# A change to a kernel

A Trainium2 kernel in raw Bass. Each change is traced through the code before it is run; then its result is given, and at the end why.

## The inputs

The reference program's inputs, by name, type and shape:

~~~text
x: float32 [8, 256, 256]
ctx_1024: float32 [8, 77, 256]
L0_attn_W_qkv: float32 [256, 768]
L0_attn_W_proj: float32 [256, 256]
L0_attn_b_proj: float32 [256]
L0_xattn_wq: float32 [256, 256]
L0_xattn_bq: float32 [256]
L0_xattn_wk: float32 [256, 256]
L0_xattn_bk: float32 [256]
L0_xattn_wv: float32 [256, 256]
L0_xattn_bv: float32 [256]
L0_xattn_wo: float32 [256, 256]
L0_xattn_bo: float32 [256]
L0_ffn_Wg: float32 [8, 256]
L0_ffn_W1: float32 [8, 682, 256]
L0_ffn_W2: float32 [8, 682, 256]
L0_ffn_W3: float32 [8, 256, 682]
L1_attn_ln_gamma: float32 [256]
L1_attn_ln_beta: float32 [256]
L1_attn_Wq: float32 [256, 1024]
L1_attn_Wk: float32 [256, 1024]
L1_attn_Wv: float32 [256, 1024]
L1_attn_Wo: float32 [1024, 256]
L1_xattn_Wv: float32 [16, 16]
L1_xattn_Wk: float32 [16, 16]
L1_xattn_Wq: float32 [16, 16]
L1_xattn_Wo: float32 [256, 256]
L1_xattn_bo: float32 [256]
L1_ffn_Wr: float32 [8, 256]
L1_ffn_W1: float32 [8, 1024, 256]
L1_ffn_b1: float32 [8, 1024]
L1_ffn_W2: float32 [8, 256, 1024]
L1_ffn_b2: float32 [8, 256]
~~~

## The kernel

This version passes the check below. Parts that the changes do not touch are left out, as marked.

~~~python
import math
from contextlib import ExitStack
import concourse.bass as bass
from concourse import mybir
P = 128
ALU = mybir.AluOpType
ACT = mybir.ActivationFunctionType
AX = mybir.AxisListType
F32 = mybir.dt.float32
BF16 = mybir.dt.bfloat16
I32 = mybir.dt.int32
U32 = mybir.dt.uint32
B, S, D = 8, 256, 256
# ... lines 14 to 30 left out
def attention_crossed(nc, name, env, q_scale, wq, wk, wv, wo, bq, bk, bv, bo, w_landed, route, other_loads, experts):
# ... lines 32 to 35 left out
    DH, GROUPS, CHUNKS, HALVES = 16, 4, 2, 2
    BANKS = 7
    PITCH = 144
    units = B * CHUNKS
# ... lines 40 to 47 left out
    def part(u):
        return u // CHUNKS, u % CHUNKS
# ... lines 50 to 78 left out
    with ExitStack() as stack:
# ... lines 80 to 85 left out
        ring = stack.enter_context(nc.psum_tensor(f"{name}_ps", [P, BANKS, 512], F32))
# ... lines 87 to 92 left out
        k_bias, k_top = sb("k_bias", [P, CHUNKS, HALVES]), sb("k_top", [P, CHUNKS, HALVES])
        bv_wide = sb("bv_wide", [P, DT, P]) if bv is not None else None
        q_raw = [sb(f"q_raw{i}", [P, CHUNKS, S]) for i in range(2)]
        q_m = [sb(f"q_m{i}", [P, CHUNKS, HALVES, S]) for i in range(2)]
        k_s, k_m = sb("k_s", [P, CHUNKS, B, HALVES, SC]), sb("k_m", [P, CHUNKS, B, HALVES, SC])
# ... lines 98 to 100 left out
        rsum, o_t = sb("rsum", [P, S]), sb("o_t", [P, CHUNKS, S])
# ... lines 102 to 128 left out
        expert_banks = dict(x=p_banks[0], h=p_banks[1:] + [of_last["m", units - 1]], y=of_last["o", B - 2])
        experts["place_banks"](ring, expert_banks)
# ... lines 131 to 163 left out
        def expert_bank_free(eng, which, c=0):
# ... lines 165 to 173 left out
        with nc.Block() as block:
            @block.sync
            def _(eng):
                other_loads(eng)
                for b in range(B):
# ... lines 179 to 181 left out
                    if b == SNAPSHOT + 1:
                        for par in range(2):
                            eng.wait_ge(scattered[par], ((SNAPSHOT - par) // 2 + 1) * 64)
                        experts["load_early"](eng)
                for sc in scattered:
                    eng.wait_ge(sc, B // 2 * 64)
                experts["sync"](eng)
            @block.vector
            def _(eng):
# ... lines 191 to 231 left out
                def last_sums():
                    eng.wait_ge(values_done, units)
                    for q in range(QT_N):
                        cols = slice(q * P, (q + 1) * P)
                        linked(eng.reciprocal(rsum[:, cols], ps_o[:, S + q * P:S + (q + 1) * P]))
                        eng.tensor_tensor(o_t[:, CHUNKS - 1, cols], ps_o[:, cols], rsum[:, cols], ALU.mult).then_inc(last_out, 1)
# ... lines 238 to 251 left out
                def choose(b):
# ... lines 253 to 264 left out
                    for k in range(TOP):
                        ins = eng.tensor_tensor(chosen[:, k, :, :], route["experts"][:, :].unsqueeze(1).to_broadcast([P, QT_N, EXPERTS]),
# ... lines 267 to 287 left out
                for w in range(HALVES):
                    for c in range(CHUNKS):
# ... lines 290 to 292 left out
                        else:
                            eng.tensor_tensor(k_bias[:, c, w:w + 1], bk[:, c:c + 1], half_mask[:, w:w + 1], ALU.mult).then_inc(built, 1)
                            eng.wait_ge(built, (w * CHUNKS + c) * 2 + 1)
# ... lines 296 to 308 left out
                for u in range(units):
# ... lines 310 to 315 left out
                    if c == 0:
                        if b + 2 < B:
                            norm(b + 2)
                        if b >= 3:
                            slots(b - 3)
                            if b - 3 == SNAPSHOT:
                                experts["snapshot"](eng)
# ... lines 323 to 332 left out
                x = experts["vector_parts"](eng)
# ... lines 334 to 337 left out
                for c in range(1, experts["chunks"]):
# ... lines 339 to 349 left out
                for c in range(2, experts["chunks"]):
# ... lines 351 to 357 left out
                for n in range(2, len(EARLY)):
                    for c in range(experts["chunks"]):
# ... lines 360 to 367 left out
            def _(eng):
# ... lines 369 to 385 left out
                def take(t):
# ... lines 387 to 409 left out
                    elif t[0] == "q":
# ... lines 411 to 414 left out
                        else:
                            for c in range(CHUNKS):
# ... lines 417 to 424 left out
                    elif t[0] == "v":
                        b = t[1]
                        eng.wait_ge(cleared, 4)
                        if b >= 2:
                            eng.wait_ge(values_done, CHUNKS * (b - 1))
# ... lines 430 to 443 left out
                    eng.activation(prob[u % 2][0:SC, r, :], bank("p", u, r)[0:SC, :], ACT.Exp).then_inc(exp_done, 1)
                for s, v in w_landed:
                    eng.wait_ge(s, v)
                for t in FIRST:
                    if t[0] == "c":
                        take(t)
                norm(0)
                eng.wait_ge(built, 9)
                for t in FIRST:
                    if t[0] != "c":
                        take(t)
                norm(1)
                for t in REST:
                    take(t)
                for u in range(units):
                    b, c = part(u)
                    for t in of(START, u) + mid(u):
                        take(t)
                    for r in range(GROUPS):
                        exponential(u, r)
                    for t in of(END, u):
                        take(t)
                    if c == 0 and b + 2 < B:
                        norm(b + 2)
                    if c == 1 and b >= 1 and b - 1 < B - 2:
                        route_norm(b - 1)
                x = experts["scalar_parts"](eng)
                x["start"]()
                x["rows_out"](0)
                x["hidden"](0, 0)
                route_norm(B - 2)
                for c in range(1, experts["chunks"]):
                    x["hidden"](0, c)
                take(("r0", B - 2))
                x["rows_out"](1)
                take(("r1", B - 2))
                route_norm(B - 1)
                x["hidden"](1, 0)
                take(("r0", B - 1))
                take(("r2", B - 2))
                x["hidden"](1, 1)
                take(("r1", B - 1))
                for c in range(2, experts["chunks"]):
                    x["hidden"](1, c)
                x["rows_out"](2)
                take(("r2", B - 1))
                for n in range(2, len(EARLY)):
                    for c in range(experts["chunks"]):
                        x["hidden"](n, c)
                    if n + 1 < len(EARLY):
                        x["rows_out"](n + 1)
                x["rest"]()
            @block.gpsimd
            def _(eng):
                n_linked = [0]
                def linked(ins):
                    n_linked[0] += 1
                    ins.then_inc(link_g, 1)
                    eng.wait_ge(link_g, n_linked[0])
                def spread(b, mean_var, eps_added, by, scaled, out, ready, done):
                    eng.wait_ge(ready, b + 1)
                    linked(eng.tensor_tensor(eps_added[:, :], mean_var[:, :, 1], eps[:, 0:QT_N], ALU.add))
                    linked(eng.tensor_tensor(by[:, b % 2, :], eps_added[:, :], neg_half[:, 0:QT_N], ALU.pow))
                    linked(eng.tensor_tensor(scaled[:, :], mean_var[:, :, 0], by[:, b % 2, :], ALU.mult))
                    eng.tensor_scalar(out[:, b % 2, :], scaled[:, :], -1.0, None, ALU.mult).then_inc(done, 1)
                def norm(b):
                    spread(b, mv, veps, rstd, offset, shift_by, var_done, rstd_done)
                def route_norm(b):
                    spread(b, r_mv, r_veps, r_rstd, r_offset, r_shift_by, r_var_done, r_rstd_done)
                def bias(b):
                    xb = X[:, b * QT_N:(b + 1) * QT_N, :]
                    eng.wait_ge(xn_done, b + 1)
                    eng.tensor_tensor(xb, xb, bo[:, :].unsqueeze(1).to_broadcast([P, QT_N, D]), ALU.add).then_inc(biased, 1)
                def odds_of(b):
                    eng.wait_ge(apart_done, b + 1)
                    eng.wait_ge(slot_done, b)
                    eng.tensor_tensor(odds[:, :], env["e"][:, 0:QT_N], apart[:, :], ALU.pow).then_inc(odds_done, 1)
                def send(b, tiles=range(QT_N)):
                    par = b % 2
                    eng.wait_ge(slot_done, b + 1)
# ... lines 524 to 529 stand in the diff
                                                   xr[:, par, q, :], None).then_inc(scattered[par], 16)
                for i in range(2):
                    eng.memset(tops[i][:, :, :], 0.0).then_inc(cleared, 1)
                norm(0)
                for i in range(2):
                    eng.memset(v_s[i][:, :, :], 0.0).then_inc(cleared, 1)
                norm(1)
                for s, v in w_landed:
                    eng.wait_ge(s, v)
                if bv is not None:
                    eng.wait_ge(bias_out, 1)
                for u in range(units):
                    b, c = part(u)
                    if c == 0:
                        if b + 2 < B:
                            norm(b + 2)
                        if b >= 3:
                            send(b - 3)
                    else:
                        bias(b)
                        if b >= 1:
                            route_norm(b - 1)
                x = experts["pool_parts"](eng)
                send(B - 3)
                x["start"]()
                route_norm(B - 1)
                odds_of(B - 2)
                x["add"](0)
                send(B - 2, [0])
                odds_of(B - 1)
                send(B - 2, [1])
                send(B - 1)
                for n in range(1, len(EARLY)):
                    x["add"](n)
                x["rest"]()
            @block.tensor
            def _(eng):
                for s, v in w_landed:
                    eng.wait_ge(s, v)
                if turn_ctx:
                    eng.wait_ge(*route["ctx_landed"])
                def make(t):
                    out = bank(*t)
                    wait_free(eng, *t)
                    if t[0] == "c":
                        b0, b1, n = batches_of(t)
                        for d in range(DT):
                            for b in range(b0, b1):
                                o = (d * n + b - b0) * SC
                                ins = eng.transpose(out[:, o:o + SC], ctx_in[0:SC, b, d * P:(d + 1) * P], ident[0:SC, 0:SC])
                    elif t[0] == "b":
                        eng.wait_ge(built, 10)
                        for d in range(DT):
                            ins = eng.matmul(out[:, 0:D], bv_wide[:, d, :], wo[:, d, :], start=(d == 0), stop=(d == DT - 1))
                    elif t[0] == "k":
                        b0, b1, n = batches_of(t)
                        if turn_ctx:
                            wait_out(eng, "c", t[2])
                        for d in range(DT):
                            ins = eng.matmul(out[:, 0:n * SC], wk[:, d, t[1] * P:(t[1] + 1) * P], ct[:, d, b0:b1, :].rearrange("p b k -> p (b k)"),
                                             start=(d == 0), stop=(d == DT - 1))
                    elif t[0] == "v":
                        if turn_ctx and t[1] == 0:
                            wait_out(eng, "c", 2)
                        for d in range(DT):
                            ins = eng.matmul(out[0:SC, 0:D], ct[:, d, t[1], :], wv[:, d, :], start=(d == 0), stop=(d == DT - 1))
                    elif t[0] == "x":
                        eng.wait_ge(xn_done, t[1] + 1)
                        for d in range(DT):
                            for q in range(QT_N):
                                ins = eng.transpose(out[:, d * S + q * P:d * S + (q + 1) * P], xn[:, q, d * P:(d + 1) * P], ident[:, :])
                    elif t[0] == "q":
                        wait_out(eng, "x", t[1])
                        for c in range(CHUNKS):
                            for d in range(DT):
                                ins = eng.matmul(out[:, c * S:(c + 1) * S], wq[:, d, c * P:(c + 1) * P], xt[:, d, :], start=(d == 0), stop=(d == DT - 1))
                    elif t[0] == "o":
                        last = t[1] == B - 1
                        eng.wait_ge(o_out, CHUNKS * (t[1] + 1) - last)
                        for q in range(QT_N):
                            if last:
                                eng.wait_ge(last_out, q + 1)
                            for c in range(CHUNKS):
# ... lines 613 to 684 left out
                for u in range(units):
                    c = u % CHUNKS
# ... lines 687 to 700 left out
                x = experts["tensor_parts"](eng)
                chunks = experts["chunks"]
# ... lines 703 to 708 left out
                for c in range(1, chunks):
# ... lines 710 to 722 left out
                for c in range(2, chunks):
# ... lines 724 to 727 left out
                for n in range(2, len(EARLY)):
                    for c in range(chunks):
# ... lines 730 to 734 left out
        nc.clear_and_free_semaphores(used + experts["sems"])
        nc.all_engine_barrier()
def attention_banded(nc, name, env, q_scale, wq, wk, wv, wo, bo, x_landed, qk_landed, rest_landed, prologue, other_loads, epilogue):
    X, ident, neg_half, eps = env["X"], env["ident"], env["neg_half"], env["eps"]
    consts = prologue["consts"]
    DH, GROUPS, UNITS = 16, 4, 4
# ... lines 741 to 763 left out
    with ExitStack() as stack:
# ... lines 765 to 770 left out
        ring = [stack.enter_context(nc.psum_tensor(f"{name}_ps{i}", [P, 512], F32)) for i in range(BANKS)]
# ... lines 772 to 1093 left out
def attention_quads(nc, name, env, wq, wk, wv, wo, affine, q_scale, w_landed, x_back):
    X, ident, neg_half, eps = env["X"], env["ident"], env["neg_half"], env["eps"]
    gamma, beta = affine
    DH = 64
# ... lines 1098 to 1406 left out
                            make(*e)
                values(B - 1, STEPS - 1)
                for q in range(QT_N):
                    projection(B - 1, q)
        nc.clear_and_free_semaphores(used)
        nc.all_engine_barrier()
MAX_BLOCKS = TILES * TOP + EXPERTS
ROWS = TABLE_BLOCKS * P
LISTED = MAX_BLOCKS + 2
def expert_weights(nc, stack, name, columns, tiles, wa, wd, b1=None, b2=None):
    def sb(n, shape):
        return stack.enter_context(nc.sbuf_tensor(f"{name}_{n}", shape, F32))
    w = dict(up=[sb(f"w_up{i}", [P, DT, columns]) for i in range(2)],
             down=[sb(f"w_down{i}", [P, tiles, D]) for i in range(2)],
             b_up=[sb(f"b_up{i}", [P, tiles]) for i in range(2)] if b1 is not None else None,
             b_down=[sb(f"b_down{i}", [P, D]) for i in range(2)] if b1 is not None else None,
             landed=[nc.alloc_semaphore(f"{name}_weights{i}") for i in range(2)], loads=4 if b1 is not None else 2)
    def load(eng, e, par):
        landed = w["landed"][par]
        def one(d):
            return d[bass.ds(e, 1)].rearrange("a r c -> (a r) c")
        eng.dma_start(w["up"][par][:, :, :], one(wa).rearrange("(c p) h -> p c h", p=P)).then_inc(landed, 16)
        eng.dma_start(w["down"][par][:, :, :], one(wd).rearrange("(k p) d -> p k d", p=P)).then_inc(landed, 16)
        if b1 is not None:
            eng.dma_start(w["b_up"][par][:, :], one(b1)).then_inc(landed, 16)
            eng.dma_start(w["b_down"][par][:, :], b2[bass.ds(e, 1), :].to_broadcast([P, D])).then_inc(landed, 16)
    w["load"] = load
    return w
def block_list(nc, stack, name, env, route):
    def tb(n, shape, dt=F32):
        return stack.enter_context(nc.sbuf_tensor(f"{name}_{n}", shape, dt))
    blocks_i = tb("blocks_i", [P, EXPERTS], I32)
    base_i = tb("base_i", [P, EXPERTS + 1], I32)
    list_i = tb("list_i", [P, LISTED], I32)
    tokens = tb("tokens", [P, EXPERTS])
    blocks_f = tb("blocks_f", [P, EXPERTS])
    cum_f = tb("cum_f", [P, EXPERTS + 1])
    past = tb("past", [P, LISTED, EXPERTS - 1])
    list_f = tb("list_f", [P, LISTED])
    done = tb("done", [P, EXPERTS + 1])
    link_v, made = nc.alloc_semaphore(f"{name}_link_v"), nc.alloc_semaphore(f"{name}_made")
    n_early = max(i for _, i in EARLY) + 1
    def snapshot(eng):
        for k, (e, i) in enumerate(EARLY):
            eng.tensor_scalar(full[:, k:k + 1], route["taken"][:, e:e + 1], float((e * REGION + i + 1) * P), None, ALU.is_ge)
    full = tb("full", [P, len(EARLY)])
    def compute(eng):
        n = [0]
        def linked(ins):
            n[0] += 1
            ins.then_inc(link_v, 1)
            eng.wait_ge(link_v, n[0])
        eng.memset(done[:, :], 0.0)
        linked(eng.tensor_tensor(tokens[:, :], route["taken"][:, :], env["regions"][:, :], ALU.subtract))
        linked(eng.tensor_reduce(done[:, 0:len(EARLY) // n_early], full[:, :].rearrange("p (e i) -> p e i", i=n_early), AX.X, ALU.add))
        linked(eng.tensor_scalar(blocks_i[:, :], tokens[:, :], float(P - 1), None, ALU.add))
        linked(eng.tensor_scalar(blocks_i[:, :], blocks_i[:, :], 7, None, ALU.logical_shift_right))
        linked(eng.tensor_copy(blocks_f[:, :], blocks_i[:, :]))
        linked(eng.tensor_tensor(blocks_f[:, :], blocks_f[:, :], done[:, 0:EXPERTS], ALU.subtract))
        linked(eng.tensor_scalar(blocks_f[:, :], blocks_f[:, :], 1.0, None, ALU.max))
        eng.tensor_copy(blocks_i[:, :], blocks_f[:, :])
        linked(eng.memset(cum_f[:, :], 0.0))
        linked(eng.tensor_tensor_scan(cum_f[:, 1:EXPERTS + 1], env["ones"][:, 0:EXPERTS], blocks_f[:, :], 0.0,
                                      ALU.mult, ALU.add))
        eng.tensor_copy(base_i[:, :], cum_f[:, :])
        linked(eng.tensor_scalar(blocks_f[:, :], blocks_f[:, :], -1.0, float(REGION), ALU.mult, ALU.add))
        linked(eng.tensor_tensor(blocks_f[:, :], blocks_f[:, :], done[:, 1:EXPERTS + 1], ALU.add))
        linked(eng.tensor_tensor(blocks_f[:, :], blocks_f[:, :], done[:, 0:EXPERTS], ALU.subtract))
        shape = [P, LISTED, EXPERTS - 1]
        linked(eng.tensor_tensor(past[:, :, :], env["numbers"][:, 0:LISTED].unsqueeze(2).to_broadcast(shape),
                                 cum_f[:, 1:EXPERTS].unsqueeze(1).to_broadcast(shape), ALU.is_ge))
        linked(eng.tensor_tensor(past[:, :, :], past[:, :, :],
                                 blocks_f[:, 0:EXPERTS - 1].unsqueeze(1).to_broadcast(shape), ALU.mult))
        linked(eng.tensor_reduce(list_f[:, :], past[:, :, :], AX.X, ALU.add))
        linked(eng.tensor_scalar(list_f[:, :], list_f[:, :], done[:, 0:1], None, ALU.add))
        eng.tensor_scalar(done[:, 0:EXPERTS], done[:, 0:EXPERTS], float(-P), None, ALU.mult).then_inc(link_v, 1)
        n[0] += 1
        eng.tensor_tensor(list_i[:, :], list_f[:, :], env["numbers"][:, 0:LISTED], ALU.add).then_inc(made, 1)
        eng.wait_ge(link_v, n[0])
        linked(eng.tensor_tensor(route["taken"][:, :], route["taken"][:, :], done[:, 0:EXPERTS], ALU.add))
# ... lines 1487 to 1493 stand in the diff
GATED_COLUMNS = (2 * GATED_FULL + 1) * P
GATED_TILES = GATED_FULL + 1
PLAIN_TILES = 8
def moe(nc, inner, name, env, gated, weights, listed, route=None, afterwards=None):
    ident = env["ident"]
    CHUNKS = 3 if gated else 4
    n_w = weights["loads"]
    E = len(EARLY)
    used = list(listed["sems"])
    def sem(n):
        used.append(nc.alloc_semaphore(f"{name}_{n}"))
        return used[-1]
    def up_products(c):
        if not gated:
            return [(k * P, (2 * c + k) * P) for k in range(2)]
        if c < 2:
            return [(k * P, (2 * c + k) * P) for k in range(2)] + [((2 + k) * P, (GATED_FULL + 2 * c + k) * P) for k in range(2)]
        return [(0, 4 * P), (P, 2 * GATED_FULL * P), (2 * P, (GATED_FULL + 4) * P)]
    def tb(n, shape, dt=F32):
        return inner.enter_context(nc.sbuf_tensor(f"{name}_{n}", shape, dt))
    table = route["table"]
    blocks_i, base_i, list_i = listed["blocks"], listed["base"], listed["list"]
    rows_landed, y_stored = sem("rows_landed"), sem("y_stored")
    banks = {}
    def place_banks(ring, where):
        banks.update(h=[ring[:, i, :] for i in where["h"]], y=ring[:, where["y"], :], x=ring[:, where["x"], :])
    w_up, w_down, b_up, b_down = (weights[k] for k in ("up", "down", "b_up", "b_down"))
    weights_landed = weights["landed"]
    rows = tb("rows", [P, ROW])
    spare = env["ctx_in"][:, :, :].rearrange("p b d -> p (b d)")
    early_rows = [spare[:, n * ROW:(n + 1) * ROW] for n in range(E)]
    early_landed = sem("early_landed")
    about = tb("about", [P, ROW - D])
    from_end, token = tb("from_end", [P, 1]), tb("token", [P, 1], I32)
    parts, gate = tb("parts", [P, TOP]), tb("gate", [P, 1])
    plain_y = None if gated else tb("plain_y", [P, D])
    turn, carried = tb("turn", [P, 1]), sem("carried")
    about_taken, linked_v = sem("about_taken"), sem("linked_v")
    rows_t = tb("rows_t", [P, DT, P])
    mid = spare[:, E * ROW:E * ROW + CHUNKS * 2 * P].rearrange("p (c s) -> p c s", c=CHUNKS) if gated else None
    hid = tb("hid", [P, CHUNKS, 2 * P])
    y = tb("y", [P, D])
    rows_turned, rows_ready = sem("rows_turned"), sem("rows_ready")
    up_done, mid_done, hid_done = sem("up"), sem("mid"), sem("hid")
    down_done, y_done = sem("down"), sem("y")
    cleared, through = sem("cleared"), sem("through")
    def experts_loop(eng, body, after=None):
        def experts(pair):
            for par in range(2):
                e = pair * 2 + par
                count_e = eng.value_load(blocks_i[0:1, bass.ds(e, 1)], min_val=1, max_val=TILES)
                base_e = eng.value_load(base_i[0:1, bass.ds(e, 1)], min_val=0, max_val=MAX_BLOCKS)
                with eng.Fori(0, count_e) as i:
                    n = nc.s_assert_within(base_e + i, 0, MAX_BLOCKS - 1, skip_runtime_bounds_check_because=
                                           "the experts' block counts sum to MAX_BLOCKS at most")
                    body(n, par, pair, e * REGION + i, e)
                if after and pair is not last:
                    after(e, par)
        last = EXPERTS // 2 - 1
        with eng.Fori(0, last if after else last + 1) as pair:
            experts(pair)
        if after:
            experts(last)
    def load_early(eng):
        for n, (e, i) in enumerate(EARLY):
            first = (e * REGION + i) * P
            eng.dma_start(early_rows[n][:, :], table[first:first + P, :]).then_inc(early_landed, 16)
    def sync(eng):
        eng.wait_ge(listed["made"], 1)
        def load(n):
            at = eng.value_load(list_i[0:1, bass.ds(n, 1)], min_val=0, max_val=TABLE_BLOCKS - 1)
            eng.dma_start(rows[:, :], table[bass.ds(at * P, P), :]).then_inc(rows_landed, 16)
        load(0)
        eng.wait_ge(rows_turned, count(1, E, 0))
        eng.wait_ge(about_taken, count(1, E, 0))
        load(1)
        def body(n, par, pair, place, e):
            eng.wait_ge(rows_turned, count(1, n + E + 1, 0))
            eng.wait_ge(about_taken, count(1, n + E + 1, 0))
            load(n + 2)
            eng.wait_ge(y_done, count(1, n + E, 0))
            eng.sem_inc(through, 1)
        experts_loop(eng, body, after=lambda e, par: weights["load"](eng, e + 2, par))
        last = eng.value_load(base_i[0:1, EXPERTS:EXPERTS + 1], min_val=EXPERTS, max_val=MAX_BLOCKS)
        eng.wait_ge(rows_landed, (last + 2) * 16)
        eng.sem_inc(through, 1)
        if afterwards:
            eng.wait_ge(y_stored, (last + E + 1) * 16)
            eng.sem_inc(through, 1)
            afterwards(eng)
    def pool_parts(eng):
# ... lines 1585 to 1597 left out
        def rest():
            eng.wait_ge(listed["made"], 1)
            experts_loop(eng, lambda n, par, pair, place, e: add(n + E))
            last = eng.value_load(base_i[0:1, EXPERTS:EXPERTS + 1], min_val=EXPERTS, max_val=MAX_BLOCKS)
            eng.wait_ge(y_stored, (last + E + 1) * 16)
            carry(last + E)
        return dict(start=start, add=add, rest=rest)
    def tensor_parts(eng):
        ps_h, ps_y, ps_x = banks["h"], banks["y"], banks["x"]
        def start():
            for s, n in ((rows_turned, 1), (up_done, CHUNKS), (down_done, 1)):
# ... lines 1609 to 1614 left out
        def turn_early(n):
            eng.wait_ge(early_landed, E * 16)
            turn(n, early_rows[n])
        def turn_rows(n):
            eng.wait_ge(rows_landed, (n + 1) * 16)
            turn(n + E, rows)
        def up(n, par, c):
            eng.wait_ge(hid_done, count(CHUNKS, n - 1, c))
# ... lines 1623 to 1627 left out
        def down(n, par, c):
            eng.wait_ge(hid_done, count(CHUNKS, n, c))
            if c == 0:
                eng.wait_ge(y_done, count(1, n - 1, 0))
            for k in range(2):
                ins = eng.matmul(ps_y[:, 0:D], hid[:, c, k * P:(k + 1) * P], w_down[par][:, 2 * c + k, :],
                                 start=(c == 0 and k == 0), stop=(c == CHUNKS - 1 and k == 1))
            if c == CHUNKS - 1:
# ... lines 1636 to 1641 left out
        def down_early(n):
            if gated and n == 0:
                eng.wait_ge(cleared, 1)
            for c in range(CHUNKS):
                down(n, EARLY[n][0] % 2, c)
        def body(n, par, pair, place, e):
            eng.wait_ge(weights_landed[par], (pair + 1) * (16 * n_w))
            eng.wait_ge(rows_ready, count(1, n + E, 0))
            for c in range(CHUNKS):
                up(n + E, par, c)
            turn_rows(n + 1)
            for c in range(CHUNKS):
                down(n + E, par, c)
        def rest():
            turn_rows(0)
            eng.wait_ge(listed["made"], 1)
            experts_loop(eng, body)
        return dict(start=start, turn=turn_early, up=up_early, down=down_early, rest=rest)
    def scalar_parts(eng):
        ps_h, ps_x = banks["h"], banks["x"]
        def start():
            eng.preload_act_table(ACT.Silu if gated else ACT.Gelu)
            eng.sem_inc(rows_ready, 1)
            eng.sem_inc(mid_done if gated else hid_done, CHUNKS)
# ... lines 1666 to 1669 left out
        def hidden(n, par, c):
            eng.wait_ge(up_done, count(CHUNKS, n, c))
            if gated:
                eng.wait_ge(hid_done, count(CHUNKS, n - 1, c))
# ... lines 1674 to 1691 left out
        def body(n, par, pair, place, e):
            if not gated:
                eng.wait_ge(weights_landed[par], (pair + 1) * (16 * n_w))
                eng.wait_ge(down_done, count(1, n + E - 1, 0))
            for c in range(CHUNKS):
                hidden(n + E, par, c)
            rows_out(n + E + 1)
        def rest():
            rows_out(E)
            eng.wait_ge(listed["made"], 1)
            experts_loop(eng, body)
        return dict(start=start, rows_out=rows_out, hidden=hidden_early, rest=rest)
    def vector_parts(eng):
        ps_h, ps_y = banks["h"], banks["y"]
        def start():
            if gated:
                eng.sem_inc(hid_done, CHUNKS)
                eng.memset(hid[:, CHUNKS - 1, P:2 * P], 0.0).then_inc(cleared, 1)
                eng.wait_ge(cleared, 1)
            eng.sem_inc(y_done, 1)
            eng.sem_inc(about_taken, 1)
        LINKS = 2 if gated else 3
        def linked(ins, n, k):
            ins.then_inc(linked_v, 1)
            eng.wait_ge(linked_v, n * LINKS + k + 1)
        def take_early(n):
            eng.wait_ge(early_landed, E * 16)
            eng.tensor_copy(about[:, :], early_rows[n][:, D:ROW]).then_inc(about_taken, 1)
        def take_about(n):
            eng.wait_ge(rows_landed, (n + 1) * 16)
            eng.tensor_copy(about[:, :], rows[:, D:ROW]).then_inc(about_taken, 1)
        def gates(n, expert):
            for k, op in enumerate((ALU.is_equal, ALU.not_equal)):
                ins = eng.tensor_scalar(parts[:, k:k + 1], about[:, FIRST_EXPERT - D:FIRST_EXPERT - D + 1], expert,
                                        about[:, GATE - D + k:GATE - D + k + 1], op, ALU.mult)
            linked(ins, n, 0)
        def read_early(n):
            eng.wait_ge(about_taken, count(1, n, 0))
            eng.tensor_tensor(from_end[:, :], about[:, TOKEN - D:TOKEN - D + 1], listed["full"][:, n:n + 1], ALU.mult)
            gates(n, route["experts"][:, EARLY[n][0]:EARLY[n][0] + 1])
        def read_about(n, place, e):
            eng.wait_ge(about_taken, count(1, n + E, 0))
            at = nc.s_assert_within(place, 0, TABLE_BLOCKS - SPARES - 1, skip_runtime_bounds_check_because=
                                    "an expert has REGION blocks at most")
            eng.tensor_scalar(from_end[:, :], env["row_numbers"][:, bass.ds(at, 1)], route["taken"][:, bass.ds(e, 1)],
                              about[:, TOKEN - D:TOKEN - D + 1], ALU.is_lt, ALU.mult)
            gates(n + E, route["experts"][:, bass.ds(e, 1)])
        def token_and_gate(n):
            eng.wait_ge(y_stored, (n + 1) * 16)
            eng.tensor_scalar(token[:, :], from_end[:, :], -1.0, float(TOKENS), ALU.mult, ALU.add)
            linked(eng.tensor_tensor(gate[:, :], parts[:, 0:1], parts[:, 1:2], ALU.add), n, 1)
        def gate_hidden(n, c):
            if not gated:
                return
            if c == 0:
                eng.wait_ge(down_done, count(1, n - 1, 0))
            eng.wait_ge(mid_done, count(CHUNKS, n, c))
            if c < 2:
                ins = eng.tensor_tensor(hid[:, c, :], mid[:, c, :], ps_h[c][:, 2 * P:4 * P], ALU.mult)
            else:
                eng.tensor_tensor(hid[:, c, 0:P], mid[:, c, 0:P], ps_h[c][:, 2 * P:3 * P], ALU.mult)
                ins = eng.tensor_tensor(hid[0:GATED_TAIL, c, P:2 * P], mid[0:GATED_TAIL, c, P:2 * P],
                                        ps_h[c][0:GATED_TAIL, P:2 * P], ALU.mult)
            ins.then_inc(hid_done, 1)
        def out(n, par):
            eng.wait_ge(down_done, count(1, n, 0))
            made = ps_y[:, 0:D]
            if not gated:
                linked(eng.tensor_tensor(plain_y[:, :], made, b_down[par][:, :], ALU.add), n, 2)
                made = plain_y[:, :]
            eng.tensor_scalar(y[:, :], made, gate[:, 0:1], None, ALU.mult).then_inc(y_done, 1)
        def out_early(n, e):
            if not gated:
                eng.wait_ge(weights_landed[e % 2], 16 * n_w)
            out(n, e % 2)
        def body(n, par, pair, place, e):
            if gated:
                for c in range(CHUNKS):
                    gate_hidden(n + E, c)
            else:
                eng.wait_ge(weights_landed[par], (pair + 1) * (16 * n_w))
            read_about(n, place, e)
            take_about(n + 1)
            token_and_gate(n + E)
            out(n + E, par)
        def rest():
            take_about(0)
# ... lines 1779 to 1785 stand in the diff
    with ExitStack() as stack:
        def sb(n, shape, dt=F32):
            return stack.enter_context(nc.sbuf_tensor(n, shape, dt))
        def sem(n):
            return nc.alloc_semaphore(n)
        X = sb("X", [P, TILES, D])
        ident, identb = sb("ident", [P, P]), sb("identb", [P, P], BF16)
        hmask16 = sb("hmask16", [P, 8])
        half_mask, one_row, half_ones = sb("half_mask", [P, 2]), sb("one_row", [P, 2]), sb("half_ones", [P, 2, 32])
        ctx_in, ct = sb("ctx_in", [P, B, D]), sb("ct", [P, DT, B, SC])
        wmask = sb("wmask", [P, QT_N, S - HALF_WINDOW], BF16)
        neg_half, eps, natural = sb("neg_half", [P, QT_N]), sb("eps", [P, QT_N]), sb("natural", [P, QT_N])
        env = dict(X=X, ident=ident, identb=identb, hmask16=hmask16, half_mask=half_mask, one_row=one_row, half_ones=half_ones,
                   ctx_in=ctx_in, ct=ct, e=natural, wmask=wmask, neg_half=neg_half, eps=eps)
        before, ones = sb("before", [P, P]), sb("ones", [P, P])
        numbers, regions = sb("numbers", [P, LISTED]), sb("regions", [P, EXPERTS])
        env.update(ones=ones, numbers=numbers, regions=regions)
        zero = sb("zero", [P, 1, ROW])
        row_numbers, from_end = sb("row_numbers", [P, TABLE_BLOCKS]), sb("from_end", [P, TILES])
        env.update(row_numbers=row_numbers)
        taken = [sb(f"taken{i}", [P, EXPERTS]) for i in range(2)]
        wq0, wk0, wv0 = sb("wq0", [P, DT, D]), sb("wk0", [P, DT, D]), sb("wv0", [P, DT, D])
        wo0, bo0 = sb("wo0", [P, DT, D]), sb("bo0", [P, D])
        wq1, wk1, wv1 = sb("wq1", [P, DT, D]), sb("wk1", [P, DT, D]), sb("wv1", [P, DT, D])
        wo1, bo1, bv1 = sb("wo1", [P, DT, D]), sb("bo1", [P, D]), sb("bv1", [P, DT])
        bq1, bq1s, bk1 = sb("bq1", [P, DT]), sb("bq1s", [P, DT]), sb("bk1", [P, DT])
        wr0, wr1 = sb("wr0", [P, DT, EXPERTS]), sb("wr1", [P, DT, EXPERTS])
        wq3, wk3, wv3 = sb("wq3", [P, DT, D]), sb("wk3", [P, DT, D]), sb("wv3", [P, DT, D])
        wo3, bo3 = sb("wo3", [P, DT, D]), sb("bo3", [P, D])
        wq2, wk2, wv2, wo2 = sb("wq2", [P, DT, 1024]), sb("wk2", [P, DT, 1024]), sb("wv2", [P, DT, 1024]), sb("wo2", [P, 8, D])
        w2_landed = sem("w2_landed")
        gamma, beta = sb("gamma", [P, DT]), sb("beta", [P, DT])
        consts, cleared, halves, ctx_landed = sem("consts"), sem("cleared"), sem("halves"), sem("ctx_landed")
        x_first, x_second, x_rest = sem("x_first"), sem("x_second"), sem("x_rest")
        w0_landed, w0_rest, w1_landed, w3_landed = sem("w0_landed"), sem("w0_rest"), sem("w1_landed"), sem("w3_landed")
        wr_landed, ln_landed = sem("wr_landed"), sem("ln_landed")
        bias_scaled, zeroed = sem("bias_scaled"), sem("zeroed")
        kept, x_back = [sem(f"kept{i}") for i in range(2)], [sem(f"x_back{b}") for b in range(B)]
        table = nc.dram_tensor("expert_table", [ROWS, ROW], F32, kind="Internal").ap()
        sums0 = nc.dram_tensor("sums0", [TOKENS, D], F32, kind="Internal").ap()
        x_v = a["x"].rearrange("b (q p) d -> p (b q) d", p=P)
        def tiled(w):
            return w.rearrange("(t p) n -> p t n", p=P)
        made_by_pool = [0]
        def linked(ins):
            made_by_pool[0] += 1
            ins.then_inc(consts, 1)
        def heads(eng):
            def wait():
                eng.wait_ge(consts, made_by_pool[0])
            for m in (ident, identb):
                linked(eng.memset(m[:, :], 0.0))
                wait()
                linked(eng.affine_select(out=m[:, :], in_=m[:, :], compare_op=ALU.not_equal, fill=1.0, base=0,
                                         pattern=[[-1, P]], channel_multiplier=1))
            linked(eng.memset(neg_half[:, :], -0.5))
            linked(eng.memset(eps[:, :], LN_EPS))
            w = 16
            linked(eng.memset(hmask16[:, :], 1.0))
            wait()
            linked(eng.affine_select(out=hmask16[:, :], in_=hmask16[:, :], compare_op=ALU.is_ge, fill=0.0, base=0,
                                     pattern=[[-w, P // w]], channel_multiplier=1))
            wait()
            linked(eng.affine_select(out=hmask16[:, :], in_=hmask16[:, :], compare_op=ALU.is_ge, fill=0.0, base=w - 1,
                                     pattern=[[w, P // w]], channel_multiplier=-1))
            wait()
        def window(eng):
            linked(eng.memset(wmask[:, :, :], 0.0))
            for q in range(QT_N):
                apart = q * (P - HALF_WINDOW)
                m = wmask[:, q, :]
                for sign in (1, -1):
                    eng.wait_ge(consts, made_by_pool[0])
                    linked(eng.affine_select(out=m, in_=m, compare_op=ALU.is_ge, fill=MASKED,
                                             base=HALF_WINDOW - sign * apart, pattern=[[sign, S - HALF_WINDOW]],
                                             channel_multiplier=-sign))
        def others(eng):
            linked(eng.memset(natural[:, :], math.e))
            linked(eng.memset(ones[:, :], 1.0))
            eng.wait_ge(consts, made_by_pool[0])
# ... lines 1866 to 1898 left out
        prologue = dict(consts=consts, heads_made=9, window_made=14, heads=heads, window=window, others=others, vector=vector_constants,
# ... lines 1900 to 1928 left out
        routes = [dict(wr=wr, taken=t, experts=numbers[:, 0:EXPERTS], before=before, ones=ones, from_end=from_end,
# ... lines 1930 to 1947 left out
        with ExitStack() as inner:
            weights = expert_weights(nc, inner, "L0f", GATED_COLUMNS, GATED_TILES, a["w12_0"], a["w3_0"])
            listed = block_list(nc, inner, "L0r", env, routes[0])
            experts = moe(nc, inner, "L0f", env, True, weights, listed, route=routes[0], afterwards=load_tokens)
            attention_crossed(nc, "L0x", env, 16 ** -0.5, wq1, wk1, wv1, wo1, bq1s, bk1, bv1, bo1,
                              ((w1_landed, W1), (wr_landed, 32)), routes[0], first_experts(weights), experts)
        attention_quads(nc, "L1a", env, wq2, wk2, wv2, wo2, (gamma, beta), 1 / 8, ((w2_landed, 64), (ln_landed, 32)), x_back)
        with ExitStack() as inner:
            weights = expert_weights(nc, inner, "L1f", PLAIN_TILES * P, PLAIN_TILES, a["w1_1"], a["w2_1"], a["b1_1"], a["b2_1"])
            listed = block_list(nc, inner, "L1r", env, routes[1])
            experts = moe(nc, inner, "L1f", env, False, weights, listed, route=routes[1])
            attention_crossed(nc, "L1x", env, D ** -0.5, wq3, wk3, wv3, wo3, None, None, None, bo3,
                              ((w3_landed, W3),), routes[1], first_experts(weights), experts)
# ... lines 1961 to 1997 left out
~~~

## The check

Each version is built for the chip and then run in the instruction-level simulator with its race detector on. The run must end, and the outputs must be finite and agree with the reference within bounds. A version can fail by a data race, a semaphore race, a deadlock, NaN or inf, wrong values, a read of memory that it has not written, or a refusal by the build. The simulator fills memory that was never written with NaN and refuses most reads of bytes that still belong to an earlier tile. The race detector takes semaphore waits and drains, with what follows from them, as order. Queue order serves between TensorE's matmuls and transposes, except in the row-tile case below; on another engine it does not order a compute instruction's write after an earlier compute instruction's read, whatever the distance. It also counts as data races, when nothing orders them, two engines on one PSUM bank and 32-partition quadrant, reads included; two matmuls from different row tiles of one tiling mode into one bank and quadrant; and two Pool instructions in which different Q7 cores both read or both write the same 16 partitions, the cores being counted from each operand's start partition. A wait on an engine's compute instruction covers its earlier compute instructions. Most reads of SBUF or PSUM bytes last written under another tensor's name are refused, padding included.

## Change 1, to the kernel above

~~~diff
--- before.py
+++ after.py
@@ -524,6 +524,8 @@
                     if b == 0:
                         for s, v in route["zeroed"]:
                             eng.wait_ge(s, v)
+                    if b == SNAPSHOT + 1:
+                        eng.wait_ge(*experts["early_landed"])
                     for q in tiles:
                         for k in range(TOP):
                             eng.indirect_dma_start(route["table"], bass.IndirectOffsetOnAxis(ap=slot_i[:, par, q, k:k + 1], axis=0),
@@ -1487,7 +1489,7 @@
     route["list_blocks"] = compute
     return dict(blocks=blocks_i, base=base_i, list=list_i, full=full, snapshot=snapshot, made=made, sems=[link_v, made])
 EARLY = [(0, 0), (0, 1), (1, 0), (1, 1)]
-SNAPSHOT = 4
+SNAPSHOT = 0
 GATED_FULL = 5
 GATED_TAIL = 42
 TAIL_AT = 64
@@ -1779,7 +1781,7 @@
             experts_loop(eng, body)
         return dict(start=start, take_early=take_early, hidden=gate_hidden, read_early=read_early,
                     token_and_gate=token_and_gate, out=out_early, rest=rest)
-    return dict(place_banks=place_banks, chunks=CHUNKS, snapshot=listed["snapshot"], load_early=load_early, sync=sync,
+    return dict(place_banks=place_banks, chunks=CHUNKS, early_landed=(early_landed, E * 16), snapshot=listed["snapshot"], load_early=load_early, sync=sync,
                 pool_parts=pool_parts, tensor_parts=tensor_parts, scalar_parts=scalar_parts, vector_parts=vector_parts, sems=used)
 OUT_NAME = "out_0_dram"
 def decoder(nc, a):
~~~

### Trace

1. Hunks in order.
 - `send` on Pool: at `b == SNAPSHOT + 1` it waits on `experts["early_landed"]` before its scatters.
 - `SNAPSHOT` goes from 4 to 0. This moves the Vector `snapshot`, the SP `load_early` and the two `scattered` waits.
 - `moe` returns `early_landed=(early_landed, E * 16)`, a pair of semaphore and 64. No buffer, bank, tag or shape changes.

2. SP, with b = 1. The loop waits `scattered[par]` for `((SNAPSHOT - par) // 2 + 1) * 64`. For par 0 this is (0 // 2 + 1) * 64 = 64. For par 1, -1 // 2 = -1, giving 0, a wait met at once. `send(0)` issues two tiles by two choices, 4 DMAs of 16, so 64 on `scattered[0]` is exactly batch 0. The old values were 192 and 128, batches 0, 2, 4 and 1, 3. The formula remains right.

3. Could another increment meet either wait? `send(2)` also raises `scattered[0]`, but on Pool it follows `send(1)`, which now waits for 64 on `early_landed`. Those loads are issued after both SP waits. `send(1)` raises `scattered[1]` only after the same wait. Neither wait sees a second source.

4. Does the new wait close a cycle? Pool issues `send(0)` at b = 3, c = 0, and `send(1)` at b = 4, c = 0. `send(0)` needs `slot_done` at 1 and the zeroing; it does not need `early_landed`, because 0 is not SNAPSHOT + 1. SP then gets 64 and issues four loads, each adding 16. `early_landed` reaches 64 and `send(1)` proceeds. Before `send(1)` Pool has already issued `norm(6)`, `bias(0..3)` and `route_norm(0..2)`. The SP lines ahead of the `if` (179-181) are left out; nothing printed makes a batch 0 or 1 step on SP depend on `send(1)`. No cycle appears in the printed lines.

5. DRAM: `load_early` reads table rows of experts 0 and 1, blocks 0 and 1. After one batch those blocks are probably partial, so batches 1 and up will write into them. Is any scatter unordered with the read? `send(0)` is before it by `scattered[0]`. `send(1)` waits for all 64. By the Trainium skill's DMA page, only the full count of a completion semaphore says that data has landed, and 64 is all four loads. `send(2)` and later follow that wait on Pool. The read is fenced on both sides.

6. Destination: `early_rows` are slices of `env["ctx_in"]`. Could the earlier load overwrite context that TensorE has yet to transpose? The "c" transposes read `ctx_in`. "v" of batch 0 does `wait_out(eng, "c", 2)`, and the routing of batch 0, hence `send(0)`, needs its values. `scattered[0]` at 64 therefore follows the transposes; the skill's TensorE page has matmuls completing in program order. `mid` lies after `E * ROW` and is used only in the expert phase. That race does not arise.

7. Vector: `slots(0)`, then `snapshot` at b = 3. `full` compares `taken` with `(e * REGION + i + 1) * P`. Its relation to the neighbouring `slots` calls is the one batch 4 had; `slots` itself is left out. `full` is read only by `compute` and `read_early`, much later.

8. Values: are partial early blocks counted twice or lost? With `full` 0, `from_end` = 0 and `token` = TOKENS, as for any padding row, and `done` is 0. Then `blocks_f` keeps all blocks, `list_f` adds 0 for `done[:, 0:1]`, and `taken` is unchanged, so the blocks are handled in the main loop. If a block is full after batch 0, its loaded rows are complete and `done` counts it. Snapshot and load agree on batch 0.

9. Bounds: with nothing done, 4096 routed rows over 8 experts, taking EXPERTS as 8 and TILES as 16, give at most 32 + 7 blocks, within MAX_BLOCKS = 40. `load(n + 2)` reaches index 41 at most, and LISTED is 42. `count_e` is at most 16.

10. Are partial rows finite? `send(0)` waits `route["zeroed"]`, and the load follows. The zeroing's extent is left out; ordinary partial blocks read by `load(n)` need it too.

11. `early_landed` is in `used`, returned as `sems` and cleared after the block. Its new waiter only reads it.

12. The riskiest access is the early read of partly filled table blocks beside later scatters; `eng.wait_ge(*experts["early_landed"])` closes it. The forecast is a pass, with the left-out SP lines as the remaining doubt.

Verdict before the run: it passes the check (chance of passing: 80 in 100).

### Result

The version passed the check.

## Why change 1 passed

A near version failed with a data race:

~~~text
RaceCondition: Single-core race (core 0)
WRITE(expert_table) without proper synchronization with prior op READ(expert_table) that updates L0f_early_landed to 32, but this WRITE only waited on L0f_early_landed >= 0 since its last clear or decrement (8 increments before that are not counted). Both are SDMA packets (numbered per (queue, engine) ring, over the whole run, in the order their producers registered them): prior is packets on HWDGE queue of SP (qSPDynamicHW) engines 0,1,2,3,4,5,6,7,8,9,10,11,12,13,14,15 (#81 on engine 0); current is packet #16 on SWDGE queue 0 (qPoolDynamic) engine 0: different DMA queues, and nothing but a wa [cut]
[cut]
~~~

From that version to this one:

~~~diff
--- before.py
+++ after.py
@@ -525,4 +525,6 @@
                         for s, v in route["zeroed"]:
                             eng.wait_ge(s, v)
+                    if b == SNAPSHOT + 1:
+                        eng.wait_ge(*experts["early_landed"])
                     for q in tiles:
                         for k in range(TOP):
@@ -1488,5 +1490,5 @@
     return dict(blocks=blocks_i, base=base_i, list=list_i, full=full, snapshot=snapshot, made=made, sems=[link_v, made])
 EARLY = [(0, 0), (0, 1), (1, 0), (1, 1)]
-SNAPSHOT = 3
+SNAPSHOT = 0
 GATED_FULL = 5
 GATED_TAIL = 42
@@ -1780,5 +1782,5 @@
         return dict(start=start, take_early=take_early, hidden=gate_hidden, read_early=read_early,
                     token_and_gate=token_and_gate, out=out_early, rest=rest)
-    return dict(place_banks=place_banks, chunks=CHUNKS, snapshot=listed["snapshot"], load_early=load_early, sync=sync,
+    return dict(place_banks=place_banks, chunks=CHUNKS, early_landed=(early_landed, E * 16), snapshot=listed["snapshot"], load_early=load_early, sync=sync,
                 pool_parts=pool_parts, tensor_parts=tensor_parts, scalar_parts=scalar_parts, vector_parts=vector_parts, sems=used)
 OUT_NAME = "out_0_dram"
~~~

The place most likely to break is the DRAM table. `load_early` on SP reads the table rows of the `EARLY` blocks, while Pool's later scatters write `route["table"]` on another DMA queue. With `SNAPSHOT = 0` only batch 0 (256 × 2 = 512 rows) has been scattered, so later batches still fill those blocks.

Before the read, SP waits for `scattered[0]` at 64, which is the four DMAs of `send(0)`; the wait for parity 1 is for 0. After it, `send(1)` waits on `experts["early_landed"]`, the pair `(early_landed, E * 16)`, so 64: all four loads. Every later `send` follows on Pool. The rule that only the full count means the data has landed is the Trainium skill's DMA page.

The near version had `SNAPSHOT = 3` and no such wait. Its message names a WRITE of `expert_table` on qPoolDynamic against the READ that raises `L0f_early_landed` to 32, likely the second load, of block (0, 1), with the writer having waited only for 0. The starting kernel has no such wait either. With `SNAPSHOT = 4` it was likely protected by the data: after five batches those blocks had filled. The added wait replaces that dependence on the input. SNAPSHOT 0 without the wait: not run.

On a chip. No chip run of this version is shown, and a pass in the simulator leaves that open.

The trace in hindsight. The forecast was right. Step 5 decided it: it bounded the early read by `scattered[0]` at 64 on one side and `early_landed` at 64 on the other. Step 3 and step 8 recount correctly: no second source for either wait, and a block that is not full falls back to the main loop.

Several steps rested on left-out lines. Step 4 did not see the SP lines before the `if`; the run ended, so no cycle lies there. Step 6 took `wait_out(eng, "c", 2)` to cover every context transpose without the printed group bounds, and step 10 did not see the zeroing's extent; the simulator found neither race nor NaN. Step 9 assumed 8 experts.

To carry over. When a change moves a DMA read of a shared DRAM table ahead of later scatters into it, check both sides: that the earlier scatters' full count is awaited before the read, and that the next scatter awaits the full count of all the loads.
